# A change to a kernel

A Trainium2 kernel in raw Bass. Each change is traced through the code before it is run; then its result is given, and at the end why.

## The inputs

From the reference program:

~~~python
kernel_name = 'mk_hybrid_d1_jaxref_r8_807b40'
~~~

The reference program's inputs, by name, type and shape:

~~~text
L0_attn_a_x: float32 [2, 2048, 128]
L0_attn_a_w_qkv: float32 [128, 3072]
L0_attn_a_w_conv: float32 [16, 1, 13, 1]
L0_attn_a_w_fc: float32 [1024, 128]
L0_attn_a_b_fc: float32 [128]
L0_attn_b_W_attn: float32 [128, 384]
L0_attn_b_b_attn: float32 [384]
L0_attn_b_W_proj: float32 [128, 128]
L0_attn_b_b_proj: float32 [128]
L0_ffn_w_gate: float32 [352, 128]
L0_ffn_w_up: float32 [352, 128]
L0_ffn_w_down: float32 [128, 352]
~~~

## The kernel

This version passes the check below. Parts that the changes do not touch are left out, as marked.

~~~python
from contextlib import ExitStack
import concourse.bass as bass
from concourse import mybir
F32 = mybir.dt.float32
BF16 = mybir.dt.bfloat16
ALU = mybir.AluOpType
ACT = mybir.ActivationFunctionType
AX = mybir.AxisListType.X
P = 128
B, N = 2, 2048
NT = N // P
TILES = B * NT
H, DH, M = 16, 64, 32
SEG = N // M
HM = H * M
KW = 13
HALO = KW // 2
WO = 114
WI = WO + 2 * HALO
NW = 3
GRP = NW * WO
NG = -(-N // GRP)
NPAD = NG * GRP + 2 * HALO
HG = 4
U = HG * B
CH = H * DH // P
ITERS = 6
WN = NW * NG
LEAD = 2 * ITERS
F = 352
NWT = 6 * P + F
FK = (P, P, F - 2 * P)
BLK = 16
PN = TILES // 2
QN = TILES // 4
FILL = 4
HB, D = 16, 8
QD = 4
# ... lines 39 to 45 left out
FRONT_A, FRONT_B, SCORE_BANK, STATE_BANK, NUM_BANK = 7, 0, 1, 5, 6
ATT_FILL = {13: -4, 19: -3, 25: -2, 31: -1}
# ... lines 48 to 54 stand in the diff
            return ctx.enter_context(nc.sbuf_tensor(name, shape, dt))
        class Signals(dict):
# ... lines 57 to 59 left out
        s = Signals()
        def need(eng, name, value):
# ... lines 62 to 72 stand in the diff
        def part(n):
            used[0] += n
            return arena[:, used[0] - n:used[0]]
        AT = arena[:, :].rearrange("p (g n) -> p g n", g=HG)
        a_bd, aT_bd, wqkvT = (arena[:, k:k + n].rearrange("p (u c) -> p u c", c=P) for k, n in
                              ((NW * GRP, U * P), (NW * GRP + U * P, U * P), (B * NG * GRP, 3 * CH * P)))
        xn_store = sb("XN", [P, TILES * P])
        XN = xn_store[:, :].rearrange("p (t c) -> p t c", c=P)
        xnt = sb("xnt", [P, B * NPAD])
        XNT = xnt[:, :].rearrange("p (b n) -> p b n", b=B)
        xT = [xnt[:, k * QD * P:(k + 1) * QD * P].rearrange("p (k c) -> p k c", k=QD) for k in range(2)]
        hT = [xnt[:, (8 + 6 * k) * P:(14 + 6 * k) * P].rearrange("p (k c n) -> p k c n", k=2, c=3) for k in range(2)]
# ... lines 85 to 90 stand in the diff
        valid = sb("valid", [WI, NG * NW])
        xl = sb("xl", [P, B, M])
        G1_store = sb("G1", [P, B * HM])
# ... lines 94 to 100 stand in the diff
        a2_store = sb("a2", [P, U * M])
        a2 = a2_store[:, :].rearrange("p (u m) -> p u m", m=M)
        a2s = sb("a2s", [P, 5, U])
        small = sb("small", [P, 4])
        row = sb("row", [1, 4])
        ones = sb("ones", [1, P])
        zT_store = sb("zT", [P, U * P])
        zT = zT_store[:, :].rearrange("p (u c) -> p u c", u=U)
        hquant = [t[:, 0:2 * F].rearrange("p (k n) -> p k n", k=2) for t in (band_store, zT_store)]
        kI = sb("kI", [P, 3, P])
        late = sb("late", [P, 3 * U * P])
        y3, y3T, W3 = (late[:, k * U * P:(k + 1) * U * P].rearrange("p (u c) -> p u c", u=U) for k in range(3))
# ... lines 113 to 119 stand in the diff
        xquant = A1[:, 2 * QD * P:3 * QD * P].rearrange("p (k c) -> p k c", k=QD)
        hmoved = [S1[:, k * 2 * F:(k + 1) * 2 * F] for k in range(2)]
        S1v, A1v = (t[0:WI, :].rearrange("p (w n) -> p w n", w=NW) for t in (S1, A1))
        r1 = sb("r1", [WI, 4, NW * H])
        wn, wq = S1[:, 0:NWT], A1[:, 0:NWT]
        kv, prod = late[:, 0:NWT], late[:, NWT:2 * NWT]
        wguT = sb("wguT", [P, 2 * F])
        wdT = sb("wdT", [P, 3, P])
# ... lines 128 to 136 left out
        bias_qk = sb("bias_qk", [P, 4])
        wproj = xn_store[:, 4 * P:5 * P]
        bproj = xn_store[:, 5 * P:6 * P]
        tri = xn_store[:, 6 * P:7 * P]
# ... lines 141 to 147 stand in the diff
        phq, phk, kcum, qn = ([part(QW) for _ in range(2)] for _ in range(4))
# ... lines 149 to 154 left out
        qbd = [t[:, :].rearrange("p (h t) -> p h t", t=QW) for t in (wqkv, qbd1)]
        vbd = [t[:, 0:QD * HB * VW].rearrange("p (k n) -> p k n", k=QD) for t in (early0, early1)]
        ps = ctx.enter_context(nc.psum_tensor("ps", [P, 8, 512], F32))
# ... lines 158 to 163 stand in the diff
            return 3 if w < LEAD - 2 else 4 + w % 2
# ... lines 165 to 174 left out
        def lin_states(n):
            return n - n // NT if n > 0 else 0
        block = ctx.enter_context(nc.Block())
# ... lines 178 to 199 stand in the diff
            sp.dma_start(wattn[:, :], wattn_d).then_inc(s["b_loaded"], 16)
            for k in range(2):
                sp.dma_start(bias_qk[:, k:k + 1], battn_d[k * P:(k + 1) * P].rearrange("(p a) -> p a", a=1)).then_inc(s["b_loaded"], 16)
            sp.dma_start(bias_v[:, :], battn_d[2 * P:3 * P].rearrange("(a n) -> a n", a=1).to_broadcast([P, P])).then_inc(s["b_loaded"], 16)
            sp.dma_start(wproj[:, :], wproj_d).then_inc(s["b_loaded"], 16)
            sp.dma_start(bproj[:, :], bproj_d.rearrange("(a n) -> a n", a=1).to_broadcast([P, P])).then_inc(s["b_loaded"], 16)
            ov = out_d.rearrange("b (t p) c -> p (b t) c", p=P)
            for k in range(QN):
                sp.wait_ge(s["f_x_done"], ffn_pairs(1, 2 * k + 2))
                sp.dma_start(ov[:, QD * k:QD * (k + 1), :], X[:, QD * k:QD * (k + 1), :]).then_inc(s["stored"], 16)
            sp.wait_ge(s["stored"], 16 * QN)
        @block.gpsimd
        def _(g):
            tt = nc.gpsimd.tensor_tensor
            def blocks(t):
                return t.rearrange("p (k j) -> p k j", j=BLK)
            def ffn(p):
                def quantise_x(q):
# ... lines 218 to 220 left out
                    tt(out=xgrid, in0=xmoved, in1=xoff[:, :], op=ALU.subtract).then_inc(s["fx_grid"], 1)
                    g.wait_ge(s["fx_grid"], n + 1)
                    need(g, "fx_T", n)
                    tt(out=blocks(xquant.rearrange("p k c -> p (k c)")), in0=blocks(xgrid),
                       in1=xblk[:, 2, :].unsqueeze(2).broadcast_to([P, QD * P // BLK, BLK]), op=ALU.mult).then_inc(s["fx_quant"], 1)
                def quantise_h(r):
# ... lines 227 to 229 left out
                    tt(out=hgrid, in0=hmoved[k], in1=hoff[k][:, :], op=ALU.subtract).then_inc(s["fh_grid"], 1)
                    g.wait_ge(s["fh_grid"], n + 1)
                    need(g, "fh_T", n - 1)
                    tt(out=blocks(hquant[k].rearrange("p k n -> p (k n)")), in0=blocks(hgrid),
                       in1=hblk[k][:, 2, :].unsqueeze(2).broadcast_to([P, 2 * F // BLK, BLK]), op=ALU.mult).then_inc(s["fh_quant"], 1)
# ... lines 235 to 245 left out
            for b in range(B):
                g.memset(XNT[:, b, 0:HALO], 0.0)
                g.memset(XNT[:, b, HALO + N:NPAD], 0.0)
# ... lines 249 to 256 stand in the diff
            def layernorm_moments(p, q):
                g.wait_ge(s["stats_done"], p * TILES + (q + 1) * QD)
                tiles = slice(q * QD, (q + 1) * QD)
                def const(k):
                    return lnc[:, k:k + 1].broadcast_to([P, QD])
                steps = ((0, mv[:, tiles, 1], const(0), ALU.add), (1, ln[:, 0, tiles], const(1), ALU.pow),
                         (2, mv[:, tiles, 0], const(2), ALU.mult), (3, ln[:, 2, tiles], ln[:, 1, tiles], ALU.mult))
                for k, (o, i0, i1, op) in enumerate(steps):
                    if k in (1, 3):
                        g.wait_ge(s["moment_step"], p * TILES + q * QD + k)
# ... lines 267 to 284 stand in the diff
                g.wait_ge(s["s1_scale"], w + 1)
                need(g, "conv_done", w - NW + 1)
# ... lines 287 to 294 stand in the diff
            def lin_bias(q):
                g.wait_ge(s["lin_xb_done"], q + 1)
                tt(out=X[:, q * QD:(q + 1) * QD, :], in0=X[:, q * QD:(q + 1) * QD, :],
                   in1=bproj[:, :].unsqueeze(1).broadcast_to([P, QD, P]), op=ALU.add).then_inc(s["lin_bias_added"], 1)
# ... lines 299 to 301 left out
            def lin_qk(q):
                g.wait_ge(s["lin_kcum_done"], q + 1)
                need(g, "lin_den_done", q)
                tt(out=qk, in0=phq[q % 2], in1=kcum[q % 2], op=ALU.mult).then_inc(s["lin_qk_done"], 1)
# ... lines 306 to 351 left out
        def _(a):
            act = nc.scalar.activation
# ... lines 354 to 391 stand in the diff
            def att1_copy(w):
                a.wait_ge(s["conv_done"], w + 1)
                act(AT[:, :, w * WO:(w + 1) * WO], ps[:, conv_bank(w), 0:HG * WO].rearrange("p (g n) -> p g n", g=HG),
# ... lines 395 to 400 stand in the diff
                    att1_copy(2 * i - 2)
# ... lines 402 to 413 left out
            def att3_copies(n):
                for k in (1, 3):
                    a.wait_ge(s["p3T_done"], 4 * n + k + 1)
                    act(P3T[:, 4 * k:4 * k + 4, :], banks(5, 1, P), ACT.Copy).then_inc(s["p3T_copied_act"], 1)
            def att3_value(n):
# ... lines 419 to 425 stand in the diff
                    att1_exp(w - 1)
# ... lines 427 to 439 left out
            for k, t in enumerate((y3T, Fv, W3)):
                a.wait_ge(s["w3_done"], k + 1)
                act(t[:, :, :], banks(2 * k, 2, P), ACT.Copy).then_inc(s["w3_copied"], 1)
            def ffn(p):
                def normalise(q):
                    n = ffn_quads(p, q)
                    a.wait_ge(s["moment_step"], (p + p + 1) * TILES + (q + 1) * QD)
                    need(a, "fx_moved", n)
                    for k in range(QD):
                        t = q * QD + k
                        last = act(ps[:, X_BANK, k * P:(k + 1) * P], X[:, t, :], ACT.Identity, scale=rstd[:, t:t + 1],
                                   bias=shift[:, t:t + 1])
# ... lines 452 to 561 left out
            for n in range(TILES):
# ... lines 563 to 577 left out
                if n == 27:
                    a.wait_ge(s["lin_qn_done"], QN)
# ... lines 580 to 585 left out
        def _(v):
            tt, ts, stt = nc.vector.tensor_tensor, nc.vector.tensor_scalar, nc.vector.scalar_tensor_tensor
            reduce, copy, recip = nc.vector.tensor_reduce, nc.vector.tensor_copy, nc.vector.reciprocal
            def tile_stats(p, t):
# ... lines 590 to 611 stand in the diff
            v.wait_ge(s["w_chain"], 2)
            recip(out=blk[:, 1, :], in_=blk[:, 2, :]).then_inc(s["w_chain"], 1)
# ... lines 614 to 668 stand in the diff
                return r1[:, k, w % NW * H:(w % NW + 1) * H]
            def att1_shift(w):
                scores = att1_heads(ps[0:WI, score_bank(w), :])
                v.wait_ge(s["s1_done"], w + 1)
                reduce(out=att1_row(0, w), in_=scores, axis=AX, op=ALU.max).then_inc(s["s1_max"], 1)
# ... lines 674 to 677 left out
            def att1_sum(w):
                v.wait_ge(s["s1_exp"], w + 1)
                reduce(out=att1_row(1, w), in_=att1_heads(S1v[:, w % NW, :]), axis=AX, op=ALU.add).then_inc(s["s1_sum"], 1)
# ... lines 681 to 683 left out
                if edge:
                    v.wait_ge(s["s1_recip"], w // WN * 2 + w % WN // (WN - 1) + 1)
                    ts(out=att1_row(3, w), in0=att1_row(2, w), scalar1=valid[:, w % WN:w % WN + 1], scalar2=None,
                       op0=ALU.mult).then_inc(s["s1_scale"], 1)
            def newton_first(i):
                for hf in range(2):
                    v.wait_ge(s["y_copied"], 2 * i + hf + 1)
                    tt(out=t1[:, 4 * hf:4 * hf + 4, :], in0=kI[:, 0, :].unsqueeze(1).broadcast_to([P, 4, P]),
                       in1=y[:, 4 * hf:4 * hf + 4, :], op=ALU.subtract).then_inc(s["poly0"], 1)
            def newton_poly(i, stage, done):
                for hf in range(2):
                    v.wait_ge(s[done], 2 * i + hf + 1)
                    tt(out=t1[:, 4 * hf:4 * hf + 4, :], in0=kI[:, stage, :].unsqueeze(1).broadcast_to([P, 4, P]),
                       in1=banks(4 + hf, 1, P), op=ALU.subtract).then_inc(s[f"poly{stage}"], 1)
# ... lines 698 to 738 left out
            def ffn(p):
# ... lines 740 to 743 left out
                def scale(name, b, largest, n, free):
# ... lines 745 to 843 left out
            def lin_v(q):
# ... lines 845 to 847 left out
                tt(out=vbd[q % 2].rearrange("p k (h w) -> p k h w", w=VW)[:, :, :, 0:D],
                   in0=ps[:, FRONT_B, :].rearrange("p (k h j) -> p k h j", k=QD, j=D),
                   in1=bias_v[:, :].rearrange("p (h j) -> p h j", j=D).unsqueeze(1).broadcast_to([P, QD, HB, D]),
                   op=ALU.add).then_inc(s["lin_v_copied"], 1)
            def lin_den(q):
                v.wait_ge(s["lin_den_done"], q + 1)
                ts(out=den, in0=ps[:, FRONT_B, 0:QD * HB].rearrange("p (k h) -> p k h", h=HB), scalar1=1e-6, scalar2=None,
                   op0=ALU.add).then_inc(s["lin_den_copied"], 1)
# ... lines 856 to 858 left out
            def lin_qbd(q):
                v.wait_ge(s["lin_rdenT_done"], q + 1)
                need(v, "lin_num_done", (q - 1) * QD)
                tt(out=qn[q % 2], in0=ps[:, FRONT_A, :], in1=phq[q % 2], op=ALU.mult).then_inc(s["lin_qn_done"], 1)
# ... lines 863 to 866 left out
            def lin_mask(n):
                v.wait_ge(s["lin_s01_done"], n + 1)
                need(v, "lin_num_done", n - 1)
                tt(out=masked[n % 2][:, 0:8, :], in0=psf[:, SCORE_BANK * QW:(SCORE_BANK + 2) * QW].rearrange("p (h t) -> p h t", t=P),
                   in1=tri[:, :].unsqueeze(1).broadcast_to([P, 8, P]), op=ALU.mult).then_inc(s["lin_masked_dve"], 1)
            def lin_state(n):
                v.wait_ge(s["lin_state_added"], lin_states(n + 1))
                need(v, "lin_num_done", n)
                tt(out=state[(n + 1) % 2], in0=ps[:, STATE_BANK, 0:P], in1=blockmask[:, :], op=ALU.mult).then_inc(s["lin_state_copied"], 1)
            def lin_out(n):
                v.wait_ge(s["lin_proj_done"], n + 1)
                v.wait_ge(s["lin_bias_added"], n // QD + 1)
                tt(out=X[:, n, :], in0=ps[:, NUM_BANK, 0:P], in1=X[:, n, :], op=ALU.add).then_inc(s["lin_x_done"], 1)
# ... lines 880 to 887 stand in the diff
                    tile_stats(1, n - 1)
# ... lines 889 to 892 left out
            for r in range(PN + 3):
                step0(r)
                if r == 14:
                    v.wait_ge(s["b_loaded"], 16 * 8)
                    v.wait_ge(s["vbd_zeroed"], 2)
                    ts(out=bias_qk[:, 2:4], in0=bias_qk[:, 0:2], scalar1=1.0, scalar2=None, op0=ALU.add).then_inc(s["lin_bias_qk"], 1)
# ... lines 899 to 933 left out
                step1(r)
# ... lines 935 to 997 stand in the diff
                              start=True, stop=True)
                last.then_inc(s[name], 1)
# ... lines 1000 to 1004 left out
            def att1_conv(w):
                pe.wait_ge(s["a1_done"], w + 1)
                need(pe, "conv_copied", w if w < LEAD - 2 else w - 1)
                for g in range(HG):
                    for c in range(4):
                        h = 4 * g + c
                        last = mm(ps[32 * c:32 * c + 32, conv_bank(w), g * WO:(g + 1) * WO], A1v[:, w % NW, h * M:(h + 1) * M],
# ... lines 1012 to 1017 stand in the diff
            def newton_y(i):
                for hf in range(2):
                    pe.wait_ge(s["poly2"], 2 * i + hf + 1)
                    product(0, y, t1, hf, "Y_done")
            def newton_zT(i):
# ... lines 1023 to 1032 stand in the diff
                if i > 0:
                    att1_conv(2 * i - 2)
# ... lines 1035 to 1279 left out
def kernel(**inputs):
# ... lines 1281 to 1284 left out
    qkv = w["L0_attn_a_w_qkv"]
    taps = w["L0_attn_a_w_conv"].reshape(H, KW)
    band = np.zeros((WI, H, WO), taps.dtype)
    for t in range(KW):
        for m in range(WO):
            band[m + t, :, m] = taps[:, t]
    eye = np.eye(P, dtype=np.float32)
    token = np.arange(NG * NW)[None, :] * WO - HALO + np.arange(WI)[:, None]
    blockmask = np.kron(np.eye(HB), np.ones((D, D)))
# ... lines 1294 to 1303 stand in the diff
        "centre": np.eye(WI, WO, -HALO, dtype=np.float32),
        "valid": ((token >= 0) & (token < N)).astype(np.float32),
# ... lines 1306 to 1310 left out
    build(nc, out_d=out, **args)
    r = run_bass_kernel_spmd(nc, [{f"in_{k}": a for k, a in arrays.items()}], core_ids=[0])
    return r.results[0]["out"]
~~~

## The check

Each version is built for the chip and then run in the instruction-level simulator with its race detector on. The run must end, and the outputs must be finite and agree with the reference within bounds. A version can fail by a data race, a semaphore race, a deadlock, NaN or inf, wrong values, a read of memory that it has not written, or a refusal by the build. The simulator fills memory that was never written with NaN and refuses most reads of bytes that still belong to an earlier tile.

## Change 1, to the kernel above

~~~diff
--- before.py
+++ after.py
@@ -48,7 +48,7 @@
 LIN_FILL = {28: -4, 29: -3, 30: -2, 31: -1}
 TIE = 1.0 - 2.0 ** -23
 SQ = (RND / 6.0) ** 0.5
-def build(nc, x_d, wqkv_d, wqkvT_d, band_d, wfc_d, bfc_d, wattn_d, battn_d, wproj_d, bproj_d,
+def build(nc, x_d, wqkvT_d, band_d, wfc_d, bfc_d, wattn_d, battn_d, wproj_d, bproj_d,
           wg_d, wu_d, wd_d, eye_d, scaled_eye_d, tri_d, blockmask_d, headones_d, rowhead_d, valid_d, centre_d, out_d):
     with ExitStack() as ctx:
         def sb(name, shape, dt=F32):
@@ -62,11 +62,13 @@
             if not (isinstance(value, int) and value <= 0):
                 eng.wait_ge(s[name], value)
         X = sb("X", [P, TILES, P])
-        eye = sb("eye", [P, P])
+        eye_store = sb("eye", [P, P + 2])
+        eye = eye_store[:, 0:P]
         stats = sb("stats", [P, TILES, 6])
         mv = sb("mv", [P, TILES, 2])
         ln = sb("ln", [P, 4, TILES])
-        lnc = sb("lnc", [P, 4])
+        lnc = sb("lnc", [P, 5])
+        one = lnc[:, 4:5]
         rstd, shift = ln[:, 1, :], ln[:, 3, :]
         arena = sb("arena", [P, HG * B * NG * GRP])
         used = [0]
@@ -85,6 +87,7 @@
         sil = [xnt[:, 20 * P + k * F:20 * P + (k + 1) * F] for k in range(4)]
         wqkv, qbd1 = sb("wqkv", [P, 2 * H * DH]), sb("qbd1", [P, HR * QW])
         P3, P3T = qbd1[:, :], wqkv[:, :].rearrange("p (t c) -> p t c", c=P)
+        qkM, kqM = (t[:, :].rearrange("p (h c) -> p h c", h=H) for t in (qbd1, wqkv))
         bfc = sb("bfc", [P, P])
         band_store = sb("band", [P, H * WO])
         band = band_store[0:WI, :].rearrange("p (h n) -> p h n", h=H)
@@ -94,7 +97,6 @@
         G1 = G1_store[:, :].rearrange("p (b n) -> p b n", b=B)
         hgrid = G1_store[:, 0:2 * F]
         early0, early1 = sb("early0", [P, 3 * CH * P]), sb("early1", [P, 3 * CH * P])
-        qbd_in, kbd_in = (early0[:, k * CH * P:(k + 1) * CH * P].rearrange("p (c b m) -> p c b m", c=CH, b=B) for k in range(2))
         wfc = early0[:, 2 * CH * P:].rearrange("p (c n) -> p c n", c=CH)
         Mh = early1[:, 0:H * P].rearrange("p (h n) -> p h n", h=H)
         G3 = early1[:, H * P:].rearrange("p (b n) -> p b n", b=B)
@@ -113,7 +115,7 @@
         centre = late[0:WI, 2 * NWT:2 * NWT + WO]
         m3 = sb("m3", [P, 3, B])
         Fv = y3
-        z, y, t1 = y3, y3T, W3
+        y, t1 = y3T, W3
         S1 = sb("S1", [P, NW * HM])
         A1 = sb("A1", [P, NW * HM])
         xmoved, xgrid = (A1[:, k * QD * P:(k + 1) * QD * P] for k in range(2))
@@ -141,7 +143,6 @@
         blockmask = xn_store[:, 7 * P:8 * P]
         headones = sb("headones", [P, HB])
         rowhead = sb("rowhead", [P, HR])
-        one = sb("one", [P, 1])
         used[0] = 0
         xb = part(QW).rearrange("p (k c) -> p k c", c=P)
         xbT, eq, ek, qk = (part(QW) for _ in range(4))
@@ -158,6 +159,10 @@
         psf = ps[:, :, :].rearrange("p a b -> p (a b)")
         def banks(k, n, width):
             return psf[:, k * 512:(k + n) * 512].rearrange("p (u n) -> p u n", n=width)
+        def quad_banks(q):
+            return banks(2 * (q % 2), 2, 2 * P)
+        def pair_bank(g):
+            return 4 + g % 4
         def score_bank(w):
             return 2 if w < LEAD else 7
         def conv_bank(w):
@@ -178,22 +183,36 @@
         @block.sync
         def _(sp):
             xv = x_d.rearrange("b (t p) c -> p (b t) c", p=P)
-            for q in range(TILES // QD):
+            def load_x(q):
                 sp.dma_start(X[:, q * QD:(q + 1) * QD, :], xv[:, q * QD:(q + 1) * QD, :]).then_inc(s[f"x_loaded{q}"], 16)
+            def load_qk(half):
+                for k in range(2):
+                    c = k * CH + half * CH // 2
+                    sp.dma_start(wqkvT[:, c:c + CH // 2, :],
+                                 wqkvT_d[c * P:(c + CH // 2) * P, :].rearrange("(c p) n -> p c n", p=P)).then_inc(s[f"qk_loaded{half}"], 16)
+            load_x(0)
+            sp.dma_start(eye_store[:, :], eye_d).then_inc(s["eye_loaded"], 16)
+            load_x(1)
+            load_x(2)
+            load_qk(0)
+            load_x(3)
+            load_x(4)
+            load_qk(1)
+            for q in range(5, QN):
+                load_x(q)
             sp.wait_ge(s["wn_zeroed"], 1)
             for j, w in enumerate((wg_d, wu_d)):
                 sp.dma_start(wn[:, 3 * j * P:(3 * j + 2) * P].rearrange("p (c n) -> p c n", n=P),
                              w[0:2 * P, :].rearrange("(c p) n -> p c n", p=P)).then_inc(s["ffn_loaded"], 16)
                 sp.dma_start(wn[0:FK[2], (3 * j + 2) * P:(3 * j + 3) * P], w[2 * P:F, :]).then_inc(s["ffn_loaded"], 16)
             sp.dma_start(wn[:, 6 * P:NWT], wd_d).then_inc(s["ffn_loaded"], 16)
-            for t, d in ((eye, eye_d), (kI, scaled_eye_d), (valid, valid_d), (headones, headones_d), (rowhead, rowhead_d),
-                         (centre, centre_d)):
+            sp.dma_start(band[:, :, :], band_d).then_inc(s["band_loaded"], 16)
+            sp.dma_start(centre, centre_d).then_inc(s["band_loaded"], 16)
+            sp.dma_start(wqkvT[:, 2 * CH:, :], wqkvT_d[2 * CH * P:, :].rearrange("(c p) n -> p c n", p=P)).then_inc(s["a_loaded"], 16)
+            sp.dma_start(wfc[:, :, :], wfc_d.rearrange("(c p) n -> p c n", p=P)).then_inc(s["a_loaded"], 16)
+            for t, d in ((kI, scaled_eye_d), (valid, valid_d), (headones, headones_d), (rowhead, rowhead_d)):
                 sp.dma_start(t[tuple(slice(None) for _ in t.shape)], d).then_inc(s["consts_loaded"], 16)
-            sp.dma_start(wqkv[:, :], wqkv_d[:, 0:2 * H * DH]).then_inc(s["a_loaded"], 16)
-            sp.dma_start(wqkvT, wqkvT_d.rearrange("(c p) n -> p c n", p=P)).then_inc(s["a_loaded"], 16)
-            sp.dma_start(wfc[:, :, :], wfc_d.rearrange("(c p) n -> p c n", p=P)).then_inc(s["a_loaded"], 16)
-            sp.dma_start(bfc[:, :], bfc_d.rearrange("(a n) -> a n", a=1).to_broadcast([P, P])).then_inc(s["a_loaded"], 16)
-            sp.dma_start(band[:, :, :], band_d).then_inc(s["a_loaded"], 16)
+            sp.dma_start(bfc[:, :], bfc_d.rearrange("(a n) -> a n", a=1).to_broadcast([P, P])).then_inc(s["bfc_loaded"], 16)
             sp.wait_ge(s["av_done"], U)
             for t, d in ((tri, tri_d), (blockmask, blockmask_d)):
                 sp.dma_start(t, d).then_inc(s["b_loaded"], 16)
@@ -249,8 +268,6 @@
             for k, c in enumerate((1e-5, -0.5, -1.0, RND * 4.0 / 3.0)):
                 g.memset(lnc[:, k:k + 1], c)
             g.memset(ones[:, :], 1.0)
-            g.memset(qbd_in, 0.0)
-            g.memset(kbd_in, 0.0)
             g.memset(a_bd, 0.0)
             g.memset(one[:, :], 1.0).then_inc(s["filled"], 1)
             g.wait_ge(s["filled"], 1)
@@ -267,18 +284,14 @@
                     tt(out=ln[:, o, tiles], in0=i0, in1=i1, op=op).then_inc(s["moment_step"], 1)
             for q in range(TILES // QD):
                 layernorm_moments(0, q)
+            g.wait_ge(s["band_loaded"], 16 * 2)
+            tt(out=band[:, :, :], in0=band[:, :, :], in1=centre[:, :].unsqueeze(1).broadcast_to([WI, H, WO]),
+               op=ALU.add).then_inc(s["band_done"], 1)
             g.wait_ge(s["w_chain"], 6)
             tt(out=wn, in0=prod, in1=offset[:, :], op=ALU.subtract).then_inc(s["w_grid"], 1)
             g.wait_ge(s["w_grid"], 1)
             tt(out=blocks(wq), in0=blocks(wn), in1=blk[:, 2, :].unsqueeze(2).broadcast_to([P, NWT // BLK, BLK]),
                op=ALU.mult).then_inc(s["w_quant"], 1)
-            g.wait_ge(s["a_loaded"], 16 * 5)
-            g.wait_ge(s["consts_loaded"], 16 * 6)
-            tt(out=band[:, :, :], in0=band[:, :, :], in1=centre[:, :].unsqueeze(1).broadcast_to([WI, H, WO]),
-               op=ALU.add).then_inc(s["band_done"], 1)
-            g.wait_ge(s["xn_done"], TILES)
-            tt(out=X[:, :, :], in0=X[:, :, :], in1=bfc[:, :].unsqueeze(1).broadcast_to([P, TILES, P]),
-               op=ALU.add).then_inc(s["bfc_added"], 1)
             g.wait_ge(s["mh_done"], 2)
             g.memset(vbd[0], 0.0).then_inc(s["vbd_zeroed"], 1)
             def att1_scale(w):
@@ -287,8 +300,15 @@
                 tt(out=A1v[:, w % NW, :].rearrange("p (h m) -> p h m", m=M), in0=S1v[:, w % NW, :].rearrange("p (h m) -> p h m", m=M),
                    in1=r1[:, 3, w % NW * H:(w % NW + 1) * H].unsqueeze(2).broadcast_to([WI, H, M]),
                    op=ALU.mult).then_inc(s["a1_done"], 1)
+            def bfc_add(q):
+                tt(out=X[:, q * QD:(q + 1) * QD, :], in0=X[:, q * QD:(q + 1) * QD, :],
+                   in1=bfc[:, :].unsqueeze(1).broadcast_to([P, QD, P]), op=ALU.add).then_inc(s["bfc_added"], 1)
+            g.wait_ge(s["wT_done"], 1)
+            g.wait_ge(s["bfc_loaded"], 16)
             for w in range(B * WN):
                 att1_scale(w)
+                if w >= LEAD and w % NW == 0:
+                    bfc_add((w - LEAD) // NW)
             g.wait_ge(s["w3_done"], 2)
             g.memset(vbd[1], 0.0).then_inc(s["vbd_zeroed"], 1)
             (step0, finish0), (step1, _) = ffn(0), ffn(1)
@@ -354,38 +374,61 @@
             def held(name, value):
                 a.wait_ge(s[name], value)
                 a.nop(nofuse=True)
-            for k in range(TILES // 4):
-                a.wait_ge(s["xnT_done"], 4 * k + 4)
-                b, t = divmod(4 * k, NT)
-                act(XNT[:, b, HALO + t * P:HALO + (t + 4) * P], ps[:, k % 2, :], ACT.Copy).then_inc(s["xnT_copied"], 1)
+            def normalise_tiles(q):
+                a.wait_ge(s["moment_step"], (q + 1) * QD)
+                for t in range(q * QD, q * QD + 3):
+                    last = act(XN[:, t, :], X[:, t, :], ACT.Identity, scale=rstd[:, t:t + 1], bias=shift[:, t:t + 1])
+                last.then_inc(s["xn_act"], 1)
+            def xnT_copy(q):
+                b, t = divmod(q * QD, NT)
+                a.wait_ge(s["xnT_done"], q + 1)
+                if q == QN - 1:
+                    a.wait_ge(s["xl_copied"], QN)
+                act(XNT[:, b, HALO + t * P:HALO + (t + QD) * P].rearrange("p (k c) -> p k c", c=P), quad_banks(q)[:, :, 0:P],
+                    ACT.Copy).then_inc(s["xnT_copied"], 1)
+            def product_copy(t, g):
+                a.wait_ge(s["pairs_done"], g + 1)
+                act(t[:, g % 4 * 4:g % 4 * 4 + 4, :], banks(pair_bank(g), 1, P), ACT.Copy).then_inc(s["pairs_copied_act"], 1)
+            def g_copy(t, k, bank):
+                a.wait_ge(s["g_done"], k + 1)
+                act(t[:, :, k % 2 * HM // 2:(k % 2 + 1) * HM // 2].rearrange("p b (h m) -> p b h m", m=M),
+                    ps[:, bank, :].rearrange("p (h b m) -> p b h m", b=B, m=M), ACT.Copy,
+                    scale=DH ** -0.5 / SEG).then_inc(s["g_copied"], 1)
+            for q in range(QN):
+                normalise_tiles(q)
+                if q > 0:
+                    xnT_copy(q - 1)
+                if q in (5, 7):
+                    product_copy(kqM, q - 4)
+            xnT_copy(QN - 1)
+            product_copy(qkM, 5)
             a.wait_ge(s["w_chain"], 4)
             act(offset[:, 0:NWT], kv[:, 0:NWT], ACT.Abs, scale=RND).then_inc(s["w_abs"], 1)
-            a.wait_ge(s["wT_done"], 1)
-            act(wguT[:, :].rearrange("p (g n) -> p g n", g=2), ps[:, 2:4, 0:F], ACT.Copy)
-            act(wdT[:, 0:2, :], ps[:, 4, 0:2 * P].rearrange("p (c n) -> p c n", n=P), ACT.Copy)
-            act(wdT[0:FK[2], 2, :], ps[0:FK[2], 4, 2 * P:3 * P], ACT.Copy).then_inc(s["wT_copied"], 1)
-            a.wait_ge(s["filled"], 1)
-            for k, (t, c) in enumerate(((qbd_in, DH ** -0.5 / SEG), (kbd_in, 1.0 / SEG))):
-                a.wait_ge(s["landmarks_done"], k + 1)
-                act(t[0:DH, :, :, 0:M], ps[0:DH, 5 + k, :].rearrange("p (c b m) -> p c b m", b=B, m=M), ACT.Copy, scale=c)
-                act(t[DH:P, :, :, M:2 * M], ps[DH:P, 5 + k, :].rearrange("p (c b m) -> p c b m", b=B, m=M),
-                    ACT.Copy, scale=c).then_inc(s["landmarks_copied"], 1)
-            for k, (t, c) in enumerate(((G1, DH ** -0.5), (G3, 1.0))):
-                a.wait_ge(s["g_done"], k + 1)
-                for b in range(B):
-                    last = act(t[:, b, :].rearrange("p (c m) -> p c m", m=2 * M),
-                               banks(2 * k, 2, P)[:, :, 2 * M * b:2 * M * (b + 1)], ACT.Copy, scale=c)
-                last.then_inc(s["g_copied"], 1)
-            for k in range(2):
+            g_copy(G1, 0, 0)
+            g_copy(G1, 1, 1)
+            product_copy(qkM, 7)
+            a.wait_ge(s["a2_shifted"], 1)
+            act(a2[:, :, :], a2[:, :, :], ACT.Exp, scale=1.0 / SEG).then_inc(s["a2_exp"], 1)
+            g_copy(G3, 2, 3)
+            a.wait_ge(s["aT_done"], 1)
+            act(aT_bd[:, 0:4, :], banks(0, 1, P), ACT.Copy).then_inc(s["aT_copied"], 1)
+            a.wait_ge(s["aT_summed"], 1)
+            act(aT_bd[:, 4:8, :], banks(1, 1, P), ACT.Copy).then_inc(s["aT_copied"], 1)
+            g_copy(G3, 3, 4)
+            def weights_copy():
+                a.wait_ge(s["wT_done"], 1)
+                act(wguT[:, :].rearrange("p (g n) -> p g n", g=2), ps[:, 5:7, 0:F], ACT.Copy)
+                act(wdT[:, 0:2, :], ps[:, 7, 0:2 * P].rearrange("p (c n) -> p c n", n=P), ACT.Copy)
+                act(wdT[0:FK[2], 2, :], ps[0:FK[2], 7, 2 * P:3 * P], ACT.Copy).then_inc(s["wT_copied"], 1)
+            weights_copy()
+            def mh_copy(k):
                 a.wait_ge(s["mh_done"], k + 1)
-                act(Mh[:, CH * k:CH * (k + 1), :], banks(4 + 2 * k, 2, P), ACT.Copy).then_inc(s["mh_copied"], 1)
-            a.wait_ge(s["a2_shifted"], 1)
-            act(a2[:, :, :], a2[:, :, :], ACT.Exp).then_inc(s["a2_exp"], 1)
-            a.wait_ge(s["aT_done"], 1)
-            act(aT_bd, banks(4, 2, P), ACT.Copy).then_inc(s["aT_copied"], 1)
+                act(Mh[:, CH * k:CH * (k + 1), :], banks(3 * k + 3, 2, P), ACT.Copy).then_inc(s["mh_copied"], 1)
             def newton_y(i, hf):
                 a.wait_ge(s["Y_done"], 2 * i + hf + 1)
-                act(y[:, 4 * hf:4 * hf + 4, :], banks(hf, 1, P), ACT.Copy, scale=0.25 if i else 1.0).then_inc(s["y_copied"], 1)
+                if i == 0:
+                    a.wait_ge(s["norm_copied"], 1)
+                act(y[:, 4 * hf:4 * hf + 4, :], banks(hf, 1, P), ACT.Copy, scale=0.25 if i else small[:, 2:3]).then_inc(s["y_copied"], 1)
             def att1_exp(w):
                 a.wait_ge(s["s1_shifted"], w + 1)
                 act(S1v[:, w % NW, :], S1v[:, w % NW, :], ACT.Exp).then_inc(s["s1_exp"], 1)
@@ -395,6 +438,8 @@
                     ACT.Copy).then_inc(s["conv_copied"], 1)
             for hf in range(2):
                 newton_y(0, hf)
+            mh_copy(0)
+            mh_copy(1)
             for i in range(ITERS):
                 att1_exp(2 * i)
                 if i > 0:
@@ -419,7 +464,7 @@
                 a.wait_ge(s["av_done"], n + 1)
                 a.wait_ge(s["s3_recip"], n + 1)
                 act(y3[:, n, :], ps[:, 6, 0:P], ACT.Copy, scale=m3[:, 2, n % B:n % B + 1]).then_inc(s["y3_done"], 1)
-            a.wait_ge(s["g_copied"], 2)
+            a.wait_ge(s["g_copied"], 4)
             for n in range(U):
                 w = LEAD + NW * n
                 if n > 0:
@@ -590,22 +635,38 @@
                 nc.vector.bn_stats(out=stats[:, t, :], in_=X[:, t, :]).then_inc(s["stats_raw"], 1)
                 v.wait_ge(s["stats_raw"], p * TILES + t + 1)
                 nc.vector.bn_aggr(out=mv[:, t, :], in_=stats[:, t, :]).then_inc(s["stats_done"], 1)
-            def normalise_quad(q):
+            def normalise_tile(q):
                 v.wait_ge(s["moment_step"], (q + 1) * QD)
-                for t in range(q * QD, (q + 1) * QD):
-                    ts(out=XN[:, t, :], in0=X[:, t, :], scalar1=rstd[:, t:t + 1], scalar2=shift[:, t:t + 1],
-                       op0=ALU.mult, op1=ALU.add).then_inc(s["xn_done"], 1)
-            for q in range(TILES // QD):
+                t = q * QD + 3
+                ts(out=XN[:, t, :], in0=X[:, t, :], scalar1=rstd[:, t:t + 1], scalar2=shift[:, t:t + 1],
+                   op0=ALU.mult, op1=ALU.add).then_inc(s["xn_dve"], 1)
+            def xl_copy(q):
+                b, k = divmod(q, QN // B)
+                v.wait_ge(s["xnT_done"], q + 1)
+                if q < QN - 1:
+                    v.wait_ge(s["xnT_copied"], q + 1)
+                copy(out=xl[:, b, 8 * k:8 * k + 8].rearrange("p (t k) -> p t k", k=2),
+                     in_=quad_banks(q)[:, :, P:P + 2]).then_inc(s["xl_copied"], 1)
+            def product_copy(t, g):
+                v.wait_ge(s["pairs_done"], g + 1)
+                copy(out=t[:, g % 4 * 4:g % 4 * 4 + 4, :], in_=banks(pair_bank(g), 1, P)).then_inc(s["pairs_copied_dve"], 1)
+            for q in range(QN):
                 v.wait_ge(s[f"x_loaded{q}"], 16)
                 for t in range(q * QD, (q + 1) * QD):
                     tile_stats(0, t)
                 if q > 0:
-                    normalise_quad(q - 1)
-            normalise_quad(TILES // QD - 1)
+                    normalise_tile(q - 1)
+                if q > 1:
+                    xl_copy(q - 2)
+                if q in (5, 7):
+                    product_copy(kqM, q - 5)
+            normalise_tile(QN - 1)
+            xl_copy(QN - 2)
             v.wait_ge(s["ffn_loaded"], 16 * 5)
             def by_block(t):
                 return t.rearrange("p (k j) -> p k j", j=BLK)
             reduce(out=blk[:, 0, :], in_=by_block(wn), axis=AX, op=ALU.max, apply_absolute_value=True).then_inc(s["w_chain"], 1)
+            xl_copy(QN - 1)
             v.wait_ge(s["w_chain"], 1)
             ts(out=blk[:, 2, :], in0=blk[:, 0, :], scalar1=1.0 / 6.0, scalar2=1e-12, op0=ALU.mult,
                op1=ALU.max).then_inc(s["w_chain"], 1)
@@ -614,55 +675,51 @@
             v.wait_ge(s["w_chain"], 3)
             stt(out=by_block(kv), in0=by_block(wn), scalar=TIE, in1=blk[:, 1, :].unsqueeze(2).broadcast_to([P, NWT // BLK, BLK]),
                 op0=ALU.mult, op1=ALU.mult).then_inc(s["w_chain"], 1)
+            product_copy(qkM, 4)
             v.wait_ge(s["w_abs"], 1)
             ts(out=offset[:, :], in0=offset[:, :], scalar1=RND_MIN, scalar2=None, op0=ALU.max).then_inc(s["w_chain"], 1)
             v.wait_ge(s["w_chain"], 5)
             tt(out=prod, in0=kv, in1=offset[:, :], op=ALU.add).then_inc(s["w_chain"], 1)
-            for b in range(B):
-                v.wait_ge(s["xnT_copied"], NT // 4 * (b + 1))
-                reduce(out=xl[:, b, :], in_=XNT[:, b, HALO:HALO + N].rearrange("p (m l) -> p m l", l=SEG),
-                       axis=AX, op=ALU.add).then_inc(s["landmark_sums"], 1)
+            product_copy(qkM, 6)
+            scores2 = banks(2, 1, M)[:, 0:U, :]
             v.wait_ge(s["sim2_done"], 1)
-            for c in range(4):
-                last = copy(out=a2[32 * c:32 * c + 32, :, :],
-                            in_=ps[32 * c:32 * c + 32, c % 2, 0:U * M].rearrange("p (u m) -> p u m", m=M))
-            last.then_inc(s["sim2_copied"], 1)
-            v.wait_ge(s["sim2_copied"], 1)
-            reduce(out=a2s[:, 0, :], in_=a2[:, :, :], axis=AX, op=ALU.max).then_inc(s["a2_chain"], 1)
+            reduce(out=a2s[:, 0, :], in_=scores2, axis=AX, op=ALU.max).then_inc(s["a2_chain"], 1)
             v.wait_ge(s["a2_chain"], 1)
-            tt(out=a2[:, :, :], in0=a2[:, :, :], in1=a2s[:, 0, :].unsqueeze(2).broadcast_to([P, U, M]),
+            v.wait_ge(s["w_quant"], 1)
+            tt(out=a2[:, :, :], in0=scores2, in1=a2s[:, 0, :].unsqueeze(2).broadcast_to([P, U, M]),
                op=ALU.subtract).then_inc(s["a2_shifted"], 1)
             v.wait_ge(s["a2_exp"], 1)
             reduce(out=a2s[:, 1, :], in_=a2[:, :, :], axis=AX, op=ALU.add).then_inc(s["a2_chain"], 1)
             v.wait_ge(s["a2_chain"], 2)
             recip(out=a2s[:, 2, :], in_=a2s[:, 1, :]).then_inc(s["a2_chain"], 1)
             v.wait_ge(s["a2_chain"], 3)
-            tt(out=a2[:, :, :], in0=a2[:, :, :], in1=a2s[:, 2, :].unsqueeze(2).broadcast_to([P, U, M]),
-               op=ALU.mult).then_inc(s["a2_chain"], 1)
-            v.wait_ge(s["a2_chain"], 4)
             v.wait_ge(s["filled"], 1)
             for c in range(4):
-                last = copy(out=a_bd[32 * c:32 * c + 32, :, 32 * c:32 * c + 32], in_=a2[32 * c:32 * c + 32, :, :])
+                k = slice(32 * c, 32 * c + 32)
+                last = tt(out=a_bd[k, :, 32 * c:32 * c + 32], in0=a2[k, :, :], in1=a2s[k, 2, :].unsqueeze(2).broadcast_to([32, U, M]),
+                          op=ALU.mult)
             last.then_inc(s["abd_done"], 1)
-            reduce(out=a2s[:, 3, :], in_=a2[:, :, :], axis=AX, op=ALU.add).then_inc(s["a2_chain"], 1)
-            v.wait_ge(s["a2_chain"], 5)
+            tt(out=a2s[:, 3, :], in0=a2s[:, 1, :], in1=a2s[:, 2, :], op=ALU.mult).then_inc(s["a2_chain"], 1)
+            v.wait_ge(s["a2_chain"], 4)
             reduce(out=small[:, 0:1], in_=a2s[:, 3, :], axis=AX, op=ALU.max).then_inc(s["a2_chain"], 1)
+            v.wait_ge(s["aT_done"], 1)
+            reduce(out=a2s[:, 4, 4:8], in_=banks(1, 1, P), axis=AX, op=ALU.add).then_inc(s["aT_summed"], 1)
             v.wait_ge(s["aT_copied"], 1)
-            reduce(out=a2s[:, 4, :], in_=aT_bd, axis=AX, op=ALU.add).then_inc(s["a2_chain"], 1)
-            v.wait_ge(s["a2_chain"], 7)
+            reduce(out=a2s[:, 4, 0:4], in_=banks(0, 1, P), axis=AX, op=ALU.add).then_inc(s["aT_summed"], 1)
+            v.wait_ge(s["aT_summed"], 2)
             reduce(out=small[:, 1:2], in_=a2s[:, 4, :], axis=AX, op=ALU.max).then_inc(s["sums_done"], 1)
             v.wait_ge(s["sums_rows_done"], 1)
-            reduce(out=row[:, 0:2], in_=ps[0:1, 6, 0:2 * P].rearrange("p (k n) -> p k n", n=P), axis=AX,
+            reduce(out=row[:, 0:2], in_=ps[0:1, 2, 0:2 * P].rearrange("p (k n) -> p k n", n=P), axis=AX,
                    op=ALU.max).then_inc(s["a2_chain"], 1)
-            v.wait_ge(s["a2_chain"], 8)
+            v.wait_ge(s["a2_chain"], 6)
             tt(out=row[:, 2:3], in0=row[:, 0:1], in1=row[:, 1:2], op=ALU.mult).then_inc(s["a2_chain"], 1)
-            v.wait_ge(s["a2_chain"], 9)
+            v.wait_ge(s["a2_chain"], 7)
             recip(out=row[:, 3:4], in_=row[:, 2:3]).then_inc(s["norm_done"], 1)
             v.wait_ge(s["norm_spread"], 1)
-            copy(out=small[:, 2:3], in_=ps[:, 7, 0:1]).then_inc(s["a2_chain"], 1)
-            v.wait_ge(s["a2_chain"], 10)
-            ts(out=z, in0=aT_bd, scalar1=small[:, 2:3], scalar2=None, op0=ALU.mult)
+            copy(out=small[:, 2:3], in_=ps[:, 2, 2 * P:2 * P + 1]).then_inc(s["norm_copied"], 1)
+            v.wait_ge(s["norm_copied"], 1)
             ts(out=zT[:, :, :], in0=a_bd, scalar1=small[:, 2:3], scalar2=None, op0=ALU.mult).then_inc(s["z0_done"], 1)
+            v.wait_ge(s["consts_loaded"], 16 * 4)
             def att1_heads(t):
                 return t.rearrange("p (h m) -> p h m", m=M)
             def att1_row(k, w):
@@ -880,8 +937,8 @@
             def lin_stats(n):
                 v.wait_ge(s["lin_x_done"], n + 1)
                 tile_stats(3, n)
-            v.wait_ge(s["bfc_added"], 1)
             for n in range(TILES):
+                v.wait_ge(s["bfc_added"], n // QD + 1)
                 att_out(n)
                 if n > 0:
                     v.wait_ge(s["att_x_done"], n)
@@ -935,63 +992,74 @@
         @block.tensor
         def _(pe):
             mm, tp = nc.tensor.matmul, nc.tensor.transpose
-            pe.wait_ge(s["consts_loaded"], 16 * 6)
-            for t in range(TILES):
-                pe.wait_ge(s["xn_done"], t + 1)
-                k = t // 4
-                if t % 4 == 0:
-                    need(pe, "xnT_copied", k - 1)
-                tp(ps[:, k % 2, (t % 4) * P:(t % 4 + 1) * P], XN[:, t, :], eye[:, :]).then_inc(s["xnT_done"], 1)
+            pe.wait_ge(s["eye_loaded"], 16)
+            def quad_transposes(q):
+                need(pe, "xnT_copied", q - 1)
+                need(pe, "xl_copied", q - 1)
+                pe.wait_ge(s["xn_act"], q + 1)
+                for k in range(QD):
+                    if k == 3:
+                        pe.wait_ge(s["xn_dve"], q + 1)
+                    last = mm(quad_banks(q)[:, k, 0:P + 2], XN[:, q * QD + k, :], eye_store[:, :], start=True, stop=True)
+                last.then_inc(s["xnT_done"], 1)
+            def pair_products(k, half):
+                need(pe, "pairs_copied_act", 2 * k - 1 + half if k else 0)
+                need(pe, "pairs_copied_dve", 2 * k - 1 + half if k else 0)
+                for c in range(4):
+                    for r in range(2):
+                        ch, rows = 4 * half + c, slice(DH * r, DH * r + DH)
+                        last = mm(banks(pair_bank(2 * half + r), 1, P)[:, c, :], wqkvT[rows, (1 - k) * CH + ch, :],
+                                  wqkvT[rows, k * CH + ch, :], start=True, stop=True)
+                        if c == 3:
+                            last.then_inc(s["pairs_done"], 1)
+            def landmark_products(t, bank, half):
+                for k in range(8):
+                    last = mm(banks(bank, 1, B * M)[:, k, :], t[:, 8 * half + 4 * (k % 2) + k // 2, :],
+                              xl[:, :, :].rearrange("p b m -> p (b m)"), start=True, stop=True)
+                last.then_inc(s["g_done"], 1)
+            for q in range(QN):
+                quad_transposes(q)
+                if q in (4, 6):
+                    half = q // 2 - 2
+                    pe.wait_ge(s[f"qk_loaded{half}"], 32)
+                    pair_products(0, half)
+            pair_products(1, 0)
+            pe.wait_ge(s["xnT_copied"], QN - 1)
+            pe.wait_ge(s["xl_copied"], QN)
+            landmark_products(kqM, 0, 0)
+            pe.wait_ge(s["pairs_copied_act"], 2)
+            pe.wait_ge(s["pairs_copied_dve"], 2)
+            landmark_products(kqM, 1, 1)
+            pair_products(1, 1)
+            pe.wait_ge(s["xnT_copied"], QN)
+            pe.wait_ge(s["g_copied"], 2)
+            for b in range(B):
+                for c in range(4):
+                    last = mm(banks(2, 1, M)[32 * c:32 * c + 32, 0:U, :].rearrange("p (g b) m -> p g b m", b=B)[:, :, b, :], xl[:, b, :],
+                              G1[:, b, :].rearrange("p (g c m) -> p g c m", c=4, m=M)[:, :, c, :], start=True, stop=True)
+            last.then_inc(s["sim2_done"], 1)
+            pe.wait_ge(s["pairs_copied_dve"], 3)
+            pe.wait_ge(s["pairs_copied_act"], 3)
+            landmark_products(qkM, 3, 0)
+            pe.wait_ge(s["abd_done"], 1)
+            for u in range(U):
+                last = tp(banks(0, 2, P)[:, u, :], a_bd[:, u, :], eye[:, :])
+            last.then_inc(s["aT_done"], 1)
+            pe.wait_ge(s["pairs_copied_dve"], 4)
+            pe.wait_ge(s["pairs_copied_act"], 4)
+            landmark_products(qkM, 4, 1)
             pe.wait_ge(s["w_quant"], 1)
             for g in range(2):
                 for c in range(3):
-                    tp(ps[:, 2 + g, c * P:c * P + FK[c]], wq[0:FK[c], (3 * g + c) * P:(3 * g + c + 1) * P],
+                    tp(ps[:, 5 + g, c * P:c * P + FK[c]], wq[0:FK[c], (3 * g + c) * P:(3 * g + c + 1) * P],
                        eye[0:FK[c], 0:FK[c]])
             for c in range(3):
-                last = tp(ps[0:FK[c], 4, c * P:(c + 1) * P], wq[:, 6 * P + c * P:6 * P + c * P + FK[c]], eye[:, :])
+                last = tp(ps[0:FK[c], 7, c * P:(c + 1) * P], wq[:, 6 * P + c * P:6 * P + c * P + FK[c]], eye[:, :])
             last.then_inc(s["wT_done"], 1)
-            pe.wait_ge(s["a_loaded"], 16 * 5)
-            pe.wait_ge(s["landmark_sums"], B)
-            for k in range(2):
-                for c in range(CH):
-                    last = mm(ps[:, 5 + k, c * B * M:(c + 1) * B * M], wqkv[:, (k * CH + c) * P:(k * CH + c + 1) * P],
-                              xl[:, :, :].rearrange("p b m -> p (b m)"), start=True, stop=True)
-                last.then_inc(s["landmarks_done"], 1)
-            pe.wait_ge(s["landmarks_copied"], 2)
-            pe.wait_ge(s["xnT_copied"], TILES // 4)
-            for r in range(2):
-                for u in range(U):
-                    for c in (r, r + 2):
-                        ch, b = 2 * (u // B) + c // 2, u % B
-                        last = mm(ps[32 * c:32 * c + 32, r, u * M:(u + 1) * M],
-                                  qbd_in[DH * r:DH * r + DH, ch, b, M * r:M * r + M],
-                                  kbd_in[DH * r:DH * r + DH, ch, b, M * r:M * r + M], start=True, stop=True)
-            last.then_inc(s["sim2_done"], 1)
-            pe.wait_ge(s["sim2_copied"], 1)
-            pe.wait_ge(s["wT_copied"], 1)
-            for k, t in enumerate((kbd_in, qbd_in)):
-                for c in range(CH):
-                    last = mm(banks(2 * k, 2, P)[:, c, :], wqkvT[:, k * CH + c, :],
-                              t[:, c, :, :].rearrange("p b m -> p (b m)"), start=True, stop=True)
-                last.then_inc(s["g_done"], 1)
-            for k in range(2):
-                for c in range(CH):
-                    last = mm(banks(4 + 2 * k, 2, P)[:, c, :], wqkvT[DH * k:DH * (k + 1), 2 * CH + c, :],
-                              wfc[DH * k:DH * (k + 1), c, :], start=True, stop=True)
-                last.then_inc(s["mh_done"], 1)
-            pe.wait_ge(s["abd_done"], 1)
-            pe.wait_ge(s["mh_copied"], 2)
-            for u in range(U):
-                last = tp(banks(4, 2, P)[:, u, :], a_bd[:, u, :], eye[:, :])
-            last.then_inc(s["aT_done"], 1)
             pe.wait_ge(s["sums_done"], 1)
             for k in range(2):
-                last = mm(ps[0:1, 6, k * P:(k + 1) * P], small[:, k:k + 1], eye[:, :], start=True, stop=True)
+                last = mm(ps[0:1, 2, k * P:(k + 1) * P], small[:, k:k + 1], eye[:, :], start=True, stop=True)
             last.then_inc(s["sums_rows_done"], 1)
-            pe.wait_ge(s["norm_done"], 1)
-            mm(ps[:, 7, 0:1], ones[:, :], row[:, 3:4], start=True, stop=True).then_inc(s["norm_spread"], 1)
-            pe.wait_ge(s["z0_done"], 1)
-            pe.wait_ge(s["g_copied"], 2)
             def product(bank, lhsT, rhs, hf, name):
                 for u in range(4):
                     last = mm(banks(bank + hf, 1, P)[:, u, :], lhsT[:, 4 * hf + u, :], rhs[:, 4 * hf + u, :],
@@ -1012,6 +1080,8 @@
                                   band[:, h, :], start=True, stop=True)
                 last.then_inc(s["conv_done"], 1)
             def newton_mid(i, stage, name):
+                if i == 0 and stage == 0:
+                    pe.wait_ge(s["mh_copied"], 1)
                 for hf in range(2):
                     pe.wait_ge(s[f"poly{stage}"], 2 * i + hf + 1)
                     product(4, y, t1, hf, name)
@@ -1023,10 +1093,26 @@
                 for hf in range(2):
                     pe.wait_ge(s["poly2"], 2 * i + hf + 1)
                     need(pe, "zT_copied", 2 * i - 1 + hf)
+                    if i == 0:
+                        pe.wait_ge(s["z0_done"], 1)
+                        pe.wait_ge(s["mh_copied"], 2)
                     product(6, t1, zT, hf, "zT_done")
+            pe.wait_ge(s["aT_copied"], 2)
             for hf in range(2):
-                product(0, aT_bd, z, hf, "Y_done")
+                product(0, aT_bd, aT_bd, hf, "Y_done")
+            pe.wait_ge(s["norm_done"], 1)
+            mm(ps[:, 2, 2 * P:2 * P + 1], ones[:, :], row[:, 3:4], start=True, stop=True).then_inc(s["norm_spread"], 1)
+            pe.wait_ge(s["a_loaded"], 16 * 2)
+            pe.wait_ge(s["g_copied"], 4)
+            pe.wait_ge(s["wT_copied"], 1)
+            for c in range(CH):
+                for k in range(2):
+                    last = mm(banks(3 * k + 3, 2, P)[:, c, :], wqkvT[DH * k:DH * (k + 1), 2 * CH + c, :],
+                              wfc[DH * k:DH * (k + 1), c, :], start=True, stop=True)
+                    if c == CH - 1:
+                        last.then_inc(s["mh_done"], 1)
             pe.wait_ge(s["band_done"], 1)
+            pe.wait_ge(s["norm_copied"], 1)
             for i in range(ITERS):
                 att1_scores(2 * i)
                 newton_mid(i, 0, "U_done")
@@ -1294,10 +1380,11 @@
     headones = np.kron(np.eye(HB), np.ones((D, 1)))
     rowhead = np.tile(np.kron(np.eye(HR), np.ones((D, 1))), (RG, 1))
     arrays = {
-        "x": w["L0_attn_a_x"], "wqkv": qkv, "wqkvT": np.ascontiguousarray(qkv.T), "band": band,
+        "x": w["L0_attn_a_x"], "wqkvT": np.ascontiguousarray(qkv.T), "band": band,
         "wfc": w["L0_attn_a_w_fc"], "bfc": w["L0_attn_a_b_fc"], "wattn": w["L0_attn_b_W_attn"],
         "battn": w["L0_attn_b_b_attn"], "wproj": w["L0_attn_b_W_proj"], "bproj": w["L0_attn_b_b_proj"],
-        "wg": w["L0_ffn_w_gate"], "wu": w["L0_ffn_w_up"], "wd": w["L0_ffn_w_down"], "eye": eye,
+        "wg": w["L0_ffn_w_gate"], "wu": w["L0_ffn_w_up"], "wd": w["L0_ffn_w_down"],
+        "eye": np.concatenate([eye, np.kron(np.eye(2, dtype=np.float32), np.ones((SEG, 1), np.float32))], axis=1),
         "scaled_eye": np.stack([7 * eye, 15 * eye, 13 * eye], axis=1),
         "tri": np.triu(np.ones((P, P), np.float32)), "blockmask": blockmask.astype(np.float32),
         "headones": headones.astype(np.float32), "rowhead": rowhead.astype(np.float32),
~~~

### Trace

1. Hunks in order.
 - `build` drops `wqkv_d`. `eye` becomes a view of `eye_store` [P, 130], and `one` becomes column 4 of `lnc`.
 - `qkM`/`kqM` are views of `qbd1`/`wqkv`. `qbd_in`, `kbd_in` and `z` go.
 - `quad_banks` uses banks 0-3 and `pair_bank` banks 4-7.
 - Sync reorders its loads under `eye_loaded`, `qk_loaded0/1`, `band_loaded` and `bfc_loaded`.
 - Pool moves the band add earlier and splits `bfc_add` into eight.
 - ACT normalises three tiles per quad and copies products. DVE takes the fourth tile and `xl_copy`.
 - The softmax chain is renumbered, and PE gets products, landmarks and a new bank plan.
 - Host: `eye` gains two segment columns.

2. Does the front pipeline cycle? For q=0, PE needs `xn_act`≥1 and `xn_dve`≥1. ACT gives the first after `moment_step` 4. DVE runs `normalise_tile(0)` in its trip q=1, after quad 1's stats.
 Middle trip, DVE q=5: stats 5, `normalise_tile(4)`, `xl_copy(3)`, then `product_copy(kqM, 0)` needs `pairs_done` 1. PE issues that after `quad_transposes(4)`, which needs `xn_dve` 5 (just given), `xnT_copied` 3 and `xl_copied` 3 (`xl_copy(2)`, trip 4).
 ACT at q=5 normalises quad 5 from stats already run, copies quad 4, then group 1. At q=7 the same holds with groups 2 and 3. No cycle.

3. Last trip: `xnT_copy(7)` waits `xl_copied` 8, while `xl_copy(7)` skips its `xnT_copied` wait. DVE reaches it after `ffn_loaded` and one reduce, and the DMAs behind that need only `wn_zeroed`. The two reads of banks 2-3 are therefore ordered DVE, then ACT; earlier quads are ordered ACT, then DVE by `v.wait_ge(s["xnT_copied"], q + 1)`. The Trainium skill's PSUM page counts two reads of a bank × quadrant as a collision, and these waits keep them apart.

4. Values of the transpose: lhsT is XN [128,128], rhs is [I | segments], so the output is XNᵀ plus two 64-token sums. Width 256 puts two outputs in each bank, and 130 columns fit. `xl_copy(q)` writes 8 entries at 8k, k=0..3: 32 per batch, equal to M.

5. Pair products: group 2·half+r lies in bank 4+group, stored at index 4·(2·half+r)+c for head 8·half+2c+r. `landmark_products` reads 8·half+4·(k%2)+k//2, which is head 8·half+k.
 With k=0 lhsT is the key weight and rhs the query weight, so `kqM` applied to `xl` gives Wqᵀ(Wk·xl), the old G1. Scale `DH ** -0.5 / SEG` equals the old product for both G1 and G3.
 Row halves alternate between matmuls; each r has its own bank, so the PSUM page's warning about row tiles sharing a bank is not met.

6. Bank reuse by pairs. `pair_products(1,0)` rewrites banks 4 and 5 after act≥1 and dve≥1, meaning groups 1 and 0. `(1,1)` rewrites 6 and 7 after both reach 2.
 Landmarks: bank 0 and bank 1 follow `xnT_copied` 7 and `xl_copied` 8, so quad 6 is out. Bank 3 comes after `xnT_copied` 8. Bank 4 comes after dve≥3, group 4. The weight transposes use 5, 6, 7 after both counts reach 4. All covered.

7. Scores: bank 2, quadrant c, output u=2g+b, head 4g+c, matching the old index. PE waited `xnT_copied` 8. G1 carries one 1/SEG, and the exp carries the other with `scale=1.0 / SEG`; the row max is taken before that positive scale. Values agree.

8. Does ACT's new order block? Group 5, abs, G1 halves, group 7, exp, G3 half, aT copy, aT copy, G3 half, weights. Group 7 needs `pair_products(1,1)`, issued before PE waits `g_copied` 2. DVE's `qkM` group 6 comes after `w_abs`, which needs `w_chain` 4, already given. `a2_shifted` needs `w_quant`, for which Pool needs `w_chain` 6 and `band_loaded` 32. No loop.

9. aT section: on `aT_done`, ACT reads bank 0 and DVE bank 1; then `aT_copied` 1 and `aT_summed` 1 swap them. Banks are disjoint at each moment. Chain counts: max 1, sum 2, recip 3, `a2s[:,3]` 4, small0 5, row 6, product 7; the waits for 6 and 7 match.
 Is small0 covered for PE? `sums_done` comes from a later instruction on DVE, whose queue is strict FIFO by the PSUM page. The write is issued earlier on that same queue, and the next reduce waits on ACT's copy in between.

10. Newton start: aT_bdᵀ·aT_bd, scaled by `small[:, 2:3]` on copy, equals the old z product. `norm_copied` orders that scalar and also the score reuse of bank 2. Mh goes to banks 3,4 and 6,7 after `g_copied` 4 and `wT_copied`. The first stage into 4,5 waits `mh_copied` 1, and zT into 6,7 waits 2 and `z0_done`.

11. Aliases in `late`: `y` is 1024..2047 and `t1` 2048..3071; `prod` ends at 2240, `centre` at 2354. Does Newton overwrite `centre` or `prod` before Pool reads them? DVE waited `w_quant`, which Pool issues after the band add and after `w_grid`; ACT's `y` follows `norm_copied`, later still. Closed.
 `wq` in A1 is read by PE before `wT_done`, which Pool awaits before `att1_scale`. `wqkvT` starts at arena column 4104, where AT's g=1 begins. The first conv follows Mh's matmuls on PE.

12. `bfc_add`: w=12,15,...,33 gives q=0..7 of 36 windows. `att_out(31)` waits 8. The X reads by normalisation precede `wT_done`. `bfc_loaded` 16 is one DMA.

13. Removed waits: `consts_loaded` is now 64 for four DMAs, awaited by DVE before kI and `valid`; `eye_loaded` serves PE; `a_loaded` 32 covers two DMAs. `ones`, `a_bd` and `one` come under `filled`, which DVE awaits before `abd_done`. Left-out lines might name retired signals; that cannot be settled here. SBUF grows by two columns of `eye` and one of `lnc`, against a dropped `one`.

14. The forecast is a pass. The riskiest new access is the shared reading of the transpose banks by ACT and DVE, closed by `a.wait_ge(s["xl_copied"], QN)` and `v.wait_ge(s["xnT_copied"], q + 1)`. The residual risk is the small0 ordering of step 9 and the unseen lines.

Verdict before the run: it passes the check (chance of passing: 85 in 100).

### Result

The version passed the check. It also gave the right result on a Trainium2 chip.

## Why change 1 passed

A near version failed with a data race:

~~~text
PsumBankConflict: PSUM bank conflict (core 0): PE WRITE(ps) and the earlier PE WRITE(ps) both use PSUM bank 4, partitions 0-31, and nothing orders them: the earlier instruction is PE instruction #17 and engine PE is only synchronized with PE instructions through #8. PSUM collision: two Tensor Engine matmuls from different row tiles (stationary operands at SBUF partitions 0 and 64, tiling mode 64x128) write the same PSUM bank quadrant (partitions 0-127 and 0-127) without ordering. The PE array runs different row tiles of one tiling mode concurrently; on trn2 this is NRT error 1004 (PSUM_COLLISION) at 4 or more fp32 columns per matmul and silently wrong sums at 1-2 columns.
[cut]
~~~

From that version to this one (the hunks that bear on the fault; 6 others are left out):

~~~diff
--- before.py
+++ after.py
@@ -1003,30 +1003,33 @@
                     last = mm(quad_banks(q)[:, k, 0:P + 2], XN[:, q * QD + k, :], eye_store[:, :], start=True, stop=True)
                 last.then_inc(s["xnT_done"], 1)
-            def pair_products(k, g):
-                need(pe, "pairs_copied_act", 2 * k)
-                need(pe, "pairs_copied_dve", 2 * k)
-                for h in range(4 * g, 4 * g + 4):
-                    r, c = DH * (h % 2), h // 2
-                    last = mm(banks(pair_bank(g), 1, P)[:, h % 4, :], wqkvT[r:r + DH, (1 - k) * CH + c, :], wqkvT[r:r + DH, k * CH + c, :],
-                              start=True, stop=True)
-                last.then_inc(s["pairs_done"], 1)
+            def pair_products(k, half):
+                need(pe, "pairs_copied_act", 2 * k - 1 + half if k else 0)
+                need(pe, "pairs_copied_dve", 2 * k - 1 + half if k else 0)
+                for c in range(4):
+                    for r in range(2):
+                        ch, rows = 4 * half + c, slice(DH * r, DH * r + DH)
+                        last = mm(banks(pair_bank(2 * half + r), 1, P)[:, c, :], wqkvT[rows, (1 - k) * CH + ch, :],
+                                  wqkvT[rows, k * CH + ch, :], start=True, stop=True)
+                        if c == 3:
+                            last.then_inc(s["pairs_done"], 1)
             def landmark_products(t, bank, half):
-                for h in range(H // 2 * half, H // 2 * half + H // 2):
-                    last = mm(banks(bank, 1, B * M)[:, h % (H // 2), :], t[:, h, :], xl[:, :, :].rearrange("p b m -> p (b m)"),
-                              start=True, stop=True)
+                for k in range(8):
+                    last = mm(banks(bank, 1, B * M)[:, k, :], t[:, 8 * half + 4 * (k % 2) + k // 2, :],
+                              xl[:, :, :].rearrange("p b m -> p (b m)"), start=True, stop=True)
                 last.then_inc(s["g_done"], 1)
             for q in range(QN):
                 quad_transposes(q)
-                if 3 <= q < 7:
-                    if q % 2:
-                        pe.wait_ge(s[f"qk_loaded{q // 5}"], 32)
-                    pair_products(0, q - 3)
+                if q in (4, 6):
+                    half = q // 2 - 2
+                    pe.wait_ge(s[f"qk_loaded{half}"], 32)
+                    pair_products(0, half)
             pair_products(1, 0)
             pe.wait_ge(s["xnT_copied"], QN - 1)
             pe.wait_ge(s["xl_copied"], QN)
             landmark_products(kqM, 0, 0)
+            pe.wait_ge(s["pairs_copied_act"], 2)
+            pe.wait_ge(s["pairs_copied_dve"], 2)
             landmark_products(kqM, 1, 1)
             pair_products(1, 1)
-            pair_products(1, 2)
             pe.wait_ge(s["xnT_copied"], QN)
             pe.wait_ge(s["g_copied"], 2)
~~~

The place most easily broken is the pair products, where 64-row operands alternate between SBUF partitions 0 and 64.

In the near version, `banks(pair_bank(g), 1, P)[:, h % 4, :]` put four consecutive heads into one bank, while `r, c = DH * (h % 2), h // 2` switched the row half at each head. For g = 0 that is bank 4, row tiles 0 and 64, with no wait between them. The message names bank 4 and those start partitions. That the two matmuls are neighbours in this group is likely, as its text does not print the lines.

The passing version writes to `pair_bank(2 * half + r)`: r = 0 goes to banks 4 and 6, r = 1 to 5 and 7, so one call gives each bank a single row tile. Reuse in the second round keeps the same r and waits for the copies through `need(pe, "pairs_copied_act", 2 * k - 1 + half if k else 0)` and its DVE twin. The Mh products likewise put rows 0-63 in banks 3-4 and rows 64-127 in banks 6-7.

The rule is on the PSUM page and in the message: different row tiles may not write one bank × quadrant at once, and software must order them. The chip run gave the right result.

The trace in hindsight. Step 5 decided it: "each r has its own bank" is the exact property that the near version lacked. Step 14 nevertheless ranked the ACT and DVE reads of the transpose banks as riskiest.

Step 9 has a false clause: "the next reduce waits on ACT's copy in between". After the `small[:, 0:1]` reduce, the next reduce waits `aT_done`, which PE increments; only the one after it waits `aT_copied`. The counts of 6 and 7 there are right.

The simulator pass settles the doubt on `small[:, 0:1]` for the checker. Step 13's doubt about left-out lines using retired signals is settled too, since the version built and ran.

To carry over. When matmuls of 64 contraction rows are regrouped, list the stationary operand's start partition against the output bank and quadrant for each matmul; different row tiles of one tiling mode may not write one bank × quadrant without a wait or an explicit drain between them.
